# A change to a kernel

A Trainium2 kernel in raw Bass. Each change is traced through the code before it is run; then its result is given, and at the end why.

## The inputs

From the reference program:

~~~python
kernel_name = 'mk_gnn_preln_d2_gnn_r8_20d13c'
~~~

The reference program's inputs, by name, type and shape:

~~~text
x: float32 [1250, 512]
src: int32 [20000]
dst: int32 [20000]
L0_gnn_norm1_g: float32 [512]
L0_gnn_norm1_b: float32 [512]
L0_gnn_norm2_g: float32 [512]
L0_gnn_norm2_b: float32 [512]
L0_gnn_W_conv: float32 [512, 512]
L0_gnn_b_conv: float32 [512]
L0_gnn_Wq: float32 [512, 512]
L0_gnn_Wk: float32 [512, 512]
L0_gnn_Wv: float32 [512, 512]
L0_gnn_Wo: float32 [512, 512]
L0_gnn_proj: float32 [256, 64]
L1_gnn_eps: float32 []
L1_gnn_W1: float32 [512, 1024]
L1_gnn_b1: float32 [1024]
L1_gnn_g1: float32 [1024]
L1_gnn_be1: float32 [1024]
L1_gnn_W2: float32 [1024, 512]
L1_gnn_b2: float32 [512]
L1_gnn_g2: float32 [512]
L1_gnn_be2: float32 [512]
~~~

## The kernel

This version passes the check below. Parts that the changes do not touch are left out, as marked.

~~~python
from contextlib import ExitStack
import concourse.bass as bass
from concourse import mybir
F32 = mybir.dt.float32
F32R = mybir.dt.float32r
F16 = mybir.dt.float16
F8 = mybir.dt.float8e4
I32 = mybir.dt.int32
U8 = mybir.dt.uint8
ALU = mybir.AluOpType
ACT = mybir.ActivationFunctionType
AX = mybir.AxisListType
P = 128
KIB = 1024
N, D, HID, E = 1250, 512, 1024, 20000
# ... lines 16 to 20 left out
FB = D // P
HB = HID // P
CH = 125
NCH = E // CH
G = 8
Q = 4
W = 50
NW = N // W
CODES = T * W
BIG = 16
COLS = [(0, 418), (418, 416), (834, 416)]
NC = len(COLS)
# ... lines 33 to 35 left out
assert all(d * WIN_MUL >> WIN_SHIFT == d // W and d * TILE_MUL >> TILE_SHIFT == d // L for d in range(N))
assert NCH == 160 and L * T == N and W * NW == N and CODES <= 512 and BIG * CH <= 2048
PARAMS = [("n1g", FB), ("n1b", FB), ("n2g", FB), ("n2b", FB), ("bc", FB),
          ("b1", HB), ("g1", HB), ("be1", HB), ("b2", FB), ("g2", FB), ("be2", FB)]
NPAR = sum(n for _, n in PARAMS)
PAR0 = {}
# ... lines 42 to 48 stand in the diff
ATT = [name for slot in SLOTS for name in slot]
assert len(SLOTS) >= NW
def conv_order():
    out = [("A", f, 0) for f in range(FB)]
    for c in range(NC):
        if c + 1 < NC:
# ... lines 55 to 58 left out
A1_FIRST = [(f, c) for f in (0, 1) for c in range(NC)]
A1_REST = [(f, c) for c in range(NC) for f in (2, 3)]
def plan_banks():
    place, used = {}, [0] * 8
    def take(name, bank):
        place[name] = (bank, used[bank])
# ... lines 65 to 71 stand in the diff
        take(f"{kind}{f}{c}", n % 8)
    for n, (f, c) in enumerate(A1_FIRST):
        take(f"B{f}{c}", n)
    for i in range(T):
        take(f"x{i}", 6)
        take(f"g{i}", 7)
    for n, (f, c) in enumerate(A1_REST):
        take(f"B{f}{c}", n)
    n = 6
    for b in range(HB):
        for c in range(NC):
            take(f"Z{b}{c}", n % 8)
            n += 1
    n = 0
    for f in range(FB):
        for c in range(NC):
            take(f"U{f}{c}", n % 6)
            n += 1
        for j in range(3):
            take(f"out{f}{j}", 6 + (3 * f + j) % 2)
    return place
PLACE = plan_banks()
W1_AT = (3, 7)
OUT_TILES = [(0, 4), (4, 8), (8, 10)]
class Own:
    def __init__(self, eng, sem):
        self.eng, self.sem, self.n = eng, sem, 0
    def mark(self, ins):
        self.n += 1
        ins.then_inc(self.sem, 1)
        return self.n
    def after(self, n):
        self.eng.wait_ge(self.sem, n)
    def step(self, ins):
        self.after(self.mark(ins))
def gnn_kernel(nc, x, src, dst, params, eps, w_conv, wq, wk, wv, wo, proj, w1, w2, out):
    with ExitStack() as ctx:
        sems = {}
        def sem(name):
            if name not in sems:
                sems[name] = ctx.enter_context(nc.semaphore(name))
            return sems[name]
        def place(name, shape, dt, kib):
            pad = nc.sbuf_tensor(name + "_at", [P, int(kib * KIB)], U8)
            pad.__enter__()
            it = nc.sbuf_tensor(name, shape, dt)
            t = it.__enter__()
            it.__exit__(None, None, None)
            pad.__exit__(None, None, None)
            return t
# ... lines 122 to 125 left out
        ident = place("ident", [P, P], F32, 4.5)
        chunk_down = place("chunk_down", [NW, NCH], F32, 5)
        chunk_up = place("chunk_up", [NW, NCH], F32, 5.625)
        par = place("par", [P, NPAR], F32, 6.25)
        half2 = place("half2", [P, 2], F32, 6.5)
        minus_half = place("minus_half", [P, T], F32, 6.53125)
        win_of_lane = place("win_of_lane", [NW, 1], F32, 6.59375)
# ... lines 133 to 142 stand in the diff
        att255 = place("att255", [P, FB], F32, 7.5625)
        st_f = place("st_f", [P, HB, NC, 6], F32, 86.25)
        mv_f = place("mv_f", [P, HB, 2], F32, 86.84375)
        mv_row = place("mv_row", [L, T, 2], F32, 86.90625)
        bn_tmp = place("bn_tmp", [P, 2, HB], F32, 87)
        bn_s = place("bn_s", [P, HB], F32, 87.09375)
# ... lines 149 to 166 left out
        S = place("S", [CH, P, NCH + G], F16, 88)
# ... lines 168 to 181 left out
        edge = place("edge", [P, 2, 2, CH], I32, 196.25)
        quo = place("quo", [P, 2, 2, CH], I32, 198.25)
# ... lines 184 to 191 left out
        code = place("code", [CH, NCH + G], F32, 205.75)
        slo = place("slo", [CH, NCH + G], F16, 206.4375)
        sel = place("sel", [NW, 2, NCH], F32, 85)
# ... lines 195 to 210 left out
        w2_s, w2_hi, w2_lo = ([place(f"w2_{kind}{f}", [P, HB, P], F32 if kind == "s" else F32R, at)
                               for f, at in enumerate(ats)]
# ... lines 213 to 218 left out
        free = [sem(f"free{i}") for i in range(8)]
        def open_group(eng, name):
            bank, turn = PLACE[name]
            if turn:
                eng.wait_ge(free[bank], turn)
            return banks[bank]
        def close_group(ins, name):
            ins.then_inc(full[PLACE[name][0]], 1)
        def read_group(eng, name):
            bank, turn = PLACE[name]
            eng.wait_ge(full[bank], turn + 1)
            return banks[bank]
        def free_group(ins, name):
            ins.then_inc(free[PLACE[name][0]], 1)
# ... lines 233 to 242 left out
        def _(sp):
# ... lines 244 to 246 left out
            for a, d in enumerate((dst_t, src_t)):
                sp.dma_start(edge[0:NCH - P, a, 1, :], d[P:NCH, :]).then_inc(sem("d_edge"), 16)
# ... lines 249 to 253 left out
            sp.wait_ge(full[PLACE["V1"][0]], PLACE["V1"][1] + 1)
            sp.dma_start(wA[:], w_t(wq)).then_inc(sem("d_wA"), 16)
            sp.wait_ge(full[PLACE["K1"][0]], PLACE["K1"][1] + 1)
            sp.dma_start(wB[:], w_t(wo)).then_inc(sem("d_wB"), 16)
            sp.wait_ge(full[PLACE["Q1"][0]], PLACE["Q1"][1] + 1)
# ... lines 259 to 281 left out
            for j, (t0, t1) in enumerate(OUT_TILES):
                sp.wait_ge(sem("s_out"), 3 * (FB - 1) + j + 1)
                sp.dma_start(out_t[:, t0:t1, (FB - 1) * P:], x1[:, t0:t1, (FB - 1) * P:]).then_inc(sem("d_out"), 16)
            sp.wait_ge(sem("d_out"), 16 * (FB - 1 + len(OUT_TILES)))
        @block.gpsimd
        def _(pool):
# ... lines 288 to 290 left out
            own.step(pool.memset(ident[:], 0.0))
            pool.affine_select(out=ident[:], in_=ident[:], compare_op=ALU.not_equal, fill=1.0, base=0,
# ... lines 293 to 295 left out
            pool.iota(chunk_down[:], [[-1, NCH]], base=NCH, channel_multiplier=0,
                      allow_small_or_imprecise_dtypes=True).then_inc(c, 1)
            pool.iota(chunk_up[:], [[1, NCH]], base=1, channel_multiplier=0,
# ... lines 299 to 303 left out
            pool.memset(code[:, NCH:], -1e6).then_inc(c, 1)
            pool.memset(slo[:, NCH:], -1.0).then_inc(c, 1)
# ... lines 306 to 315 left out
            def inverse_root(dst_ap, var, tmp, width):
                own.step(pool.tensor_scalar(tmp, var, LN_EPS, None, ALU.add))
                own.step(pool.tensor_tensor(dst_ap, tmp, minus_half[0:var.shape[0], 0:width], ALU.pow))
            def row_scales(i, n, done):
                s, b, tmp = ln_s[:, i:i + n], ln_b[:, i:i + n], ln_tmp[:, 0, i:i + n]
                inverse_root(s, mv_row[:, i:i + n, 1], tmp, n)
                own.step(pool.tensor_tensor(ln_tmp[:, 1, i:i + n], mv_row[:, i:i + n, 0], s, ALU.mult))
                pool.tensor_scalar(b, ln_tmp[:, 1, i:i + n], -1.0, None, ALU.mult).then_inc(done, 1)
            def batch_scales(k, n, g, b, done):
                s, t = bn_s[:, k:k + n], bn_t[:, k:k + n]
                inverse_root(bn_tmp[:, 1, k:k + n], mv_f[:, k:k + n, 1], bn_tmp[:, 0, k:k + n], n)
                own.step(pool.tensor_tensor(s, bn_tmp[:, 1, k:k + n], g, ALU.mult))
                own.step(pool.tensor_tensor(bn_tmp[:, 0, k:k + n], mv_f[:, k:k + n, 0], s, ALU.mult))
                pool.tensor_tensor(t, b, bn_tmp[:, 0, k:k + n], ALU.subtract).then_inc(done, 1)
            def low_rows(i):
                pool.wait_ge(sem("s_hh"), i + 1)
                pool.tensor_tensor(hl[:, i, :], hring[:, i % HR, :], hh[:, i, :], ALU.subtract)\
                    .then_inc(sem("s_hl"), 1)
            for pair in range(T // 2):
                pool.wait_ge(sem("s_mv"), pair + 1)
                row_scales(2 * pair, 2, sem("s_rs"))
                if pair == 1:
                    pool.memset(ATlo_all[:].bitcast(I32), 0).then_inc(sem("s_atlo0"), 1)
                if pair:
                    low_rows(2 * pair - 2)
                    low_rows(2 * pair - 1)
            low_rows(T - 2)
            low_rows(T - 1)
            for slot in range(len(SLOTS) + 1):
                for name in (SLOTS[slot - 1] if slot else []):
                    if name in ("UK3", "UK7"):
                        h0 = 0 if name == "UK3" else 4
# ... lines 348 to 350 left out
                        for h in range(h0, h0 + 4):
                            pool.wait_ge(free[PLACE[f"UK{h}"][0]], PLACE[f"UK{h}"][1] + 1)
                            pool.tensor_scalar(kf[:, h % 4], kf[:, h % 4], 1.0 / 16, KEPS, ALU.mult, ALU.add)\
                                .then_inc(sem("s_kf"), 1)
                    if name[:2] == "UQ":
                        h = int(name[2])
                        pool.wait_ge(free[PLACE[name][0]], PLACE[name][1] + 1)
                        pool.tensor_scalar(qf[:, h % 2], qf[:, h % 2], 1.0 / 16, KEPS, ALU.mult, ALU.add)\
# ... lines 359 to 362 left out
            pool.tensor_tensor(wc_lo[:], wA[:], wc_hi[:].bitcast(F32), ALU.subtract).then_inc(sem("s_wc"), 1)
            n = 0
            for kind, f, ci in CONV:
                if kind == "A":
                    c0, w = COLS[ci]
                    pool.wait_ge(sem("s_agh"), n + 1)
                    pool.tensor_tensor(agg_lo[:, f, c0:c0 + w], aggf[:, n % 4, 0:w],
                                       agg_hi[:, f, c0:c0 + w].bitcast(F32), ALU.subtract)\
# ... lines 371 to 374 left out
            def add_rows(i):
                pool.wait_ge(sem("s_hb"), i + 1)
                pool.wait_ge(sem("s_hhb"), i + 1)
                pool.tensor_tensor(x1[:, i, :], x1[:, i, :], hring1[:, i % 3, :], ALU.add).then_inc(sem("s_x1h"), 1)
# ... lines 379 to 385 left out
            def low_agg1(order):
                nonlocal n
                for f, ci in order:
                    c0, w = COLS[ci]
                    pool.wait_ge(sem("s_agh1"), n + 1)
                    pool.tensor_tensor(agg_lo[:, f, c0:c0 + w], aggf[:, n % 4, 0:w],
                                       agg_hi[:, f, c0:c0 + w].bitcast(F32), ALU.subtract)\
# ... lines 393 to 396 left out
            def low_z(b):
                pool.wait_ge(sem("s_ah"), b + 1)
                pool.tensor_tensor(a_lo[:, b, :], zr[:, b % 2, :], a_hi[:, b, :].bitcast(F32), ALU.subtract)\
# ... lines 400 to 409 left out
        def _(act):
# ... lines 411 to 419 left out
            def rows_T(i):
                ps = read_group(act, f"hT{i}")
                free_group(copy(hT[:, :, i * L:(i + 1) * L],
# ... lines 423 to 546 left out
            def z_out(b, ci):
# ... lines 548 to 550 left out
                ps = read_group(act, f"Z{b}{ci}")
                ins = act.activation(zr[:, b % 2, c0:c0 + w], ps[:, 0:w], ACT.Identity, bias=pcol("b1", b))
                free_group(ins, f"Z{b}{ci}")
# ... lines 554 to 574 left out
            def u_out(f, ci):
                c0, w = COLS[ci]
                ps = read_group(act, f"U{f}{ci}")
                ins = act.activation(ur[:, f % 2, c0:c0 + w], ps[:, 0:w], ACT.Identity, bias=pcol("b2", f))
                free_group(ins, f"U{f}{ci}")
            def u_norm(f):
# ... lines 581 to 583 left out
                for t0, t1 in OUT_TILES:
                    act.activation(orr[:, f % 2, t0 * L:t1 * L], ur[:, f % 2, t0 * L:t1 * L], ACT.Relu,
# ... lines 586 to 597 left out
        def _(dve):
            own = Own(dve, sem("own_dve"))
            dve.wait_ge(sem("d_edge"), 64)
            own.mark(dve.tensor_scalar(quo[:, 0], edge[:, 0], float(WIN_MUL), None, ALU.mult))
            own.step(dve.tensor_scalar(quo[:, 1], edge[:, 1], float(TILE_MUL), None, ALU.mult))
            own.mark(dve.tensor_scalar(quo[:, 0], quo[:, 0], WIN_SHIFT, None, ALU.logical_shift_right))
            own.step(dve.tensor_scalar(quo[:, 1], quo[:, 1], TILE_SHIFT, None, ALU.logical_shift_right))
            own.mark(dve.scalar_tensor_tensor(code_r[:, 0], quo[:, 0], float(CODES - W), edge[:, 0], ALU.mult, ALU.add))
            own.mark(dve.scalar_tensor_tensor(code_r[:, 2], quo[:, 1], float(-L), edge[:, 1], ALU.mult, ALU.add))
            own.mark(dve.tensor_reduce(wm[:, 0, :], quo[:, 0], AX.X, ALU.min))
            own.step(dve.tensor_reduce(wm[:, 1, :], quo[:, 0], AX.X, ALU.max))
            dve.scalar_tensor_tensor(code_r[:, 1], quo[:, 1], float(W), code_r[:, 0], ALU.mult, ALU.add)\
               .then_inc(sem("s_prep"), 1)
            def row_stats(i):
                dve.wait_ge(sem(f"d_x{i // 2}"), 16)
                own.step(dve.bn_stats(st_row[:, i % 2, :], x_tile(i)))
                ins = dve.bn_aggr(mv_row[:, i, :], st_row[:, i % 2, :])
                if i % 2:
                    ins.then_inc(sem("s_mv"), 1)
            row_stats(0)
            row_stats(1)
            dve.wait_ge(sem("s_const"), NCONST)
            ps = read_group(dve, "codes")
            own.mark(dve.tensor_copy(code[:, 0:NCH], ps[0:CH, 0:NCH]))
            n_slo = dve.tensor_copy(slo[:, 0:NCH], ps[0:CH, NCH:2 * NCH])
            free_group(n_slo, "codes")
            ps = read_group(dve, "ranges")
            own.step(dve.tensor_scalar(sel[:, 0, :], ps[0:NW, 0:NCH], win_of_lane[:, 0:1], None, ALU.is_le))
            ins = dve.scalar_tensor_tensor(sel[:, 1, :], ps[0:NW, NCH:2 * NCH], win_of_lane[:, 0:1],
                                           sel[:, 0, :], ALU.is_ge, ALU.mult)
            free_group(ins, "ranges")
# ... lines 629 to 655 stand in the diff
                elif name[:2] == "UK":
                    h = int(name[2])
                    ps = read_group(dve, name)
                    own.mark(dve.tensor_reduce(kmax[:, h, :], ps[:].rearrange("p (n m) -> p n m", n=2), AX.X, ALU.max))
                    if h % 4 == 3:
                        own.after(own.n)
                        own.step(dve.tensor_tensor(kmax1[:, h - 3:h + 1], kmax[:, h - 3:h + 1, 0],
                                                   kmax[:, h - 3:h + 1, 1], ALU.max))
                        dve.sem_inc(sem("s_kmax"), 1)
                        dve.wait_ge(sem("s_kall"), h // 4 + 1)
                        for n in range(2):
                            ins = dve.scalar_tensor_tensor(nbk[:, h - 3:h + 1, n], diag[:, 1, h - 3:h + 1, n], -1.0,
                                                           kmaxall[:, h - 3:h + 1], ALU.mult, ALU.subtract)
                        ins.then_inc(sem("s_nbk"), 1)
                elif name[:2] == "UQ":
                    h = int(name[2])
                    ps = read_group(dve, name)
                    own.step(dve.tensor_reduce(qmax[:, h, :], ps[:].rearrange("p (n m) -> p n m", n=2), AX.X, ALU.max))
                    dve.scalar_tensor_tensor(nbq[:, h, :], diag[:, 0, h, :], -1.0, qmax[:, h, :],
                                             ALU.mult, ALU.subtract).then_inc(sem("s_nbq"), 1)
                elif name[0] == "O":
                    g = int(name[1])
                    ps = read_group(dve, name)[:, 0:4 * (DH + 1)].rearrange("p (h n d) -> p h n d", h=2, n=2)
                    z = zden[:, :, :].rearrange("p a (h n) -> p a h n", h=2)
                    own.step(dve.tensor_scalar(z[:, 0], ps[:, :, :, DH], KEPS, None, ALU.add))
                    own.step(dve.reciprocal(z[:, 1], z[:, 0]))
                    for h in range(2):
                        o = attn[:, :, (2 * g + h) * DH:(2 * g + h + 1) * DH]
                        zz = zden[:, 1, 2 * h:2 * h + 2].unsqueeze(2).broadcast_to([P, 2, DH])
                        ins = dve.tensor_tensor(o, ps[:, h, :, 0:DH], zz, ALU.mult)
                    free_group(ins, name)
                elif name[0] == "D":
                    c0, w = COLS[int(name[1])]
                    if name == "D0":
                        dve.wait_ge(full[PLACE["UQ7"][0]], PLACE["UQ7"][1] + 1)
                    ps = read_group(dve, name)
                    own.mark(dve.tensor_scalar(indb[:, c0:c0 + w], ps[:, 0:w], 1.0, None, ALU.min))
                    own.step(dve.tensor_scalar(rdb[:, c0:c0 + w], ps[:, 0:w], 1.0, None, ALU.max))
                    n_deg[0] = own.mark(dve.reciprocal(rdb[:, c0:c0 + w], rdb[:, c0:c0 + w]))
                    dve.sem_inc(free[PLACE[name][0]], 1)
                elif name[:2] == "WO":
                    g = 2 * int(name[2])
                    ps = read_group(dve, name)[:].rearrange("p (f n) -> p f n", f=2)
                    if g == 0:
                        own.step(dve.tensor_scalar(neg_bc[:], pcol("bc", 0, FB), -1.0, None, ALU.mult))
                    own.step(dve.tensor_copy(att255[:, g:g + 2], ps[:, :, MAXN - 1]))
                    for f in (g, g + 1):
                        dve.scalar_tensor_tensor(hT[:, f, 0:MAXN], ps[:, f - g, :], pcol("bc", f),
                                                 hT[:, f, 0:MAXN], ALU.add, ALU.add)
                        ins = own.mark(dve.tensor_scalar(hT[:, f, MAXN:], hT[:, f, MAXN:], att255[:, f:f + 1],
                                                   pcol("bc", f), ALU.add, ALU.add))
                    own.after(own.n)
                    dve.sem_inc(free[PLACE[name][0]], 1)
            n_deg = [0]
            def feature_stats(f, ci, ap, stat_block=None):
                return dve.bn_stats(st_f[:, stat_block if stat_block is not None else f, ci, :], ap)
            taken = dve.alloc_register("taken")
# ... lines 713 to 725 stand in the diff
                    with dve.Fori(dve.snap(built, min_val=0, max_val=NCH), dve.snap(need_r, min_val=G, max_val=NCH + G - 1),
                                  G) as c:
                        c = nc.s_assert_within(c, 0, NCH, skip_runtime_bounds_check_because=
                                               "a multiple of G below NCH + G - 1, and G divides NCH")
                        lanes(c)
                        dve.reg_add(built, built, G)
                dve.end_ifs()
                with dve.Fori(lo, hi, G) as i:
                    for j in range(G):
                        if j % Q == 0:
                            dve.reg_add(taken, taken, Q)
                            dve.wait_ge(sem("s_slot"), dve.snap(taken, min_val=Q, max_val=1 << 20))
                        ins = dve.tensor_scalar(ring[:, j, :], iota_code[0:CH], code[:, bass.ds(i + j, 1)],
                                                float(-CODES * t), ALU.subtract, ALU.is_equal)
                        if j % Q == Q - 1:
                            ins.then_inc(sem("s_hot"), 1)
                dve.reg_sub(span_r, hi_r, lo_r)
                if t == 0:
                    dve.wait_ge(sem("s_atlo0"), 1)
                with dve.If_lt(big_r, span_r):
                    dve.wait_ge(sem("s_at"), t + 1)
                    dve.tensor_tensor(ATlo[:, :, t * W:(t + 1) * W],
                                      banks[t % 2][0:L, 0:CODES].rearrange("p (a b) -> p a b", a=T),
                                      AT[:, :, t * W:(t + 1) * W], ALU.subtract, saturate=False)\
# ... lines 750 to 766 stand in the diff
                    own.after(own.n)
                    dve.sem_inc(sem("s_mv1"), 1)
                for name in (SLOTS[t - 1] if t else []):
                    attention(name)
            for slot in SLOTS[NW - 1:]:
# ... lines 772 to 777 left out
            def finish_agg():
                f, ci, k, mark = pend.pop(0)
                c0, w = COLS[ci]
                own.after(mark)
                if k >= 4:
                    dve.wait_ge(sem("s_agl"), k - 3)
                dve.scalar_tensor_tensor(aggf[:, k % 4, 0:w], indb[:, c0:c0 + w], bn_t[:, f:f + 1],
                                         tmpr[:, k % 2, 0:w], ALU.mult, ALU.add).then_inc(sem("s_agf"), 1)
            for kind, f, ci in CONV:
                c0, w = COLS[ci]
                name = f"{kind}{f}{ci}"
                if kind == "A":
                    ps = read_group(dve, name)
                    if n >= 2:
                        dve.wait_ge(sem("s_agf"), n - 1)
                    mark = own.mark(dve.scalar_tensor_tensor(tmpr[:, n % 2, 0:w], ps[:, 0:w], bn_s[:, f:f + 1],
                                                             rdb[:, c0:c0 + w], ALU.mult, ALU.mult))
                    pend.append((f, ci, n, mark))
                    n += 1
                    finish_agg()
                    dve.sem_inc(free[PLACE[name][0]], 1)
                else:
                    ps = read_group(dve, name)
                    ins = dve.scalar_tensor_tensor(hT[:, f, c0:c0 + w], ps[:, 0:w], neg_bc[:, f:f + 1],
                                                   hT[:, f, c0:c0 + w], ALU.max, ALU.add)
                    free_group(ins, name)
                    dve.wait_ge(free[PLACE[name][0]], PLACE[name][1] + 1)
                    own.mark(feature_stats(f, ci, hT[:, f, c0:c0 + w]))
            own.after(own.n)
            for f in range(FB):
                own.mark(dve.bn_aggr(mv_f[:, f, :], st_f[:, f].rearrange("p c s -> p (c s)")))
            own.after(own.n)
            dve.sem_inc(sem("s_mv2"), 1)
            dve.wait_ge(sem("s_bn2"), 1)
            for j in range(N // PIECE):
                for f in (2, 3):
                    y = hT[:, f, j * PIECE:(j + 1) * PIECE]
                    dve.tensor_scalar(y, y, bn_s[:, f:f + 1], bn_t[:, f:f + 1], ALU.mult, ALU.add)\
                       .then_inc(sem("s_ynd"), 1)
            def low_rows(i):
                dve.wait_ge(sem("s_hb"), i + 1)
                dve.wait_ge(sem("s_hhb"), i + 1)
                dve.tensor_tensor(hl[:, i, :], hring1[:, i % 3, :], hh[:, i, :], ALU.subtract)\
                   .then_inc(sem("s_hlb"), 1)
            dve.wait_ge(sem("d_par"), 64)
            own.mark(dve.tensor_scalar(eps1[:], eps_col[:], 1.0, None, ALU.add))
            for i in range(T):
                if i % 5 == 0:
                    dve.wait_ge(sem(f"d_x1{i // 5}"), 16)
                ps = read_group(dve, f"x{i}")
                ins = dve.tensor_tensor(x1[:, i, :], ps[0:L, :], x1[:, i, :], ALU.add)
                free_group(ins, f"x{i}")
                dve.wait_ge(free[6], PLACE[f"x{i}"][1] + 1)
                own.step(dve.bn_stats(st_row[:, i % 2, :], x1[:, i, :]))
# ... lines 832 to 834 left out
                if i - 2 in W1_AT:
                    half = W1_AT.index(i - 2)
                    dve.wait_ge(sem("s_w1h"), half + 1)
                    dve.tensor_tensor(w1_lo[:, 2 * half:2 * half + 2, :], w1_s[:],
                                      w1_hi[:, 2 * half:2 * half + 2, :].bitcast(F32), ALU.subtract)\
# ... lines 840 to 843 left out
            for k, (f, ci) in enumerate(A1_FIRST + A1_REST):
                c0, w = COLS[ci]
                if k == 0:
                    dve.wait_ge(free[7], PLACE["g9"][1] + 1)
                ps = read_group(dve, f"B{f}{ci}")
                if k >= 4:
                    dve.wait_ge(sem("s_agl1"), k - 3)
                ins = dve.scalar_tensor_tensor(aggf[:, k % 4, 0:w], hT[:, f, c0:c0 + w], eps1[:, 0:1],
                                               ps[:, 0:w], ALU.mult, ALU.add).then_inc(sem("s_agf1"), 1)
                dve.wait_ge(sem("s_agf1"), k + 1)
                dve.sem_inc(free[PLACE[f"B{f}{ci}"][0]], 1)
            def z_stats(b, ci):
                c0, w = COLS[ci]
                bank, turn = PLACE[f"Z{b}{ci}"]
                dve.wait_ge(free[bank], turn + 1)
                own.mark(feature_stats(b, ci, zr[:, b % 2, c0:c0 + w]))
# ... lines 860 to 862 left out
            def w2_low(f):
                dve.wait_ge(sem("s_w2h"), f + 1)
                dve.tensor_tensor(w2_lo[f][:], w2_s[f][:], w2_hi[f][:].bitcast(F32), ALU.subtract)\
# ... lines 866 to 876 left out
            for ci, (c0, w) in enumerate(COLS):
                dve.wait_ge(sem("s_a"), HB + ci)
                z, hi = zr[:, (HB - 1) % 2, c0:c0 + w], a_hi[:, HB - 1, c0:c0 + w]
                own.step(dve.tensor_copy(hi, z))
                dve.tensor_tensor(a_lo[:, HB - 1, c0:c0 + w], z, hi.bitcast(F32), ALU.subtract)\
# ... lines 882 to 889 stand in the diff
                    own.step(ins)
                    dve.sem_inc(free[PLACE[f"out{f}{j}"][0]], 1)
                    dve.sem_inc(sem("s_out"), 1)
            for f in range(FB):
                for ci in range(NC):
                    c0, w = COLS[ci]
# ... lines 896 to 909 stand in the diff
                return pe.matmul(o, l, r, start=start, stop=stop, skip_group_check=True)
            pe.wait_ge(sem("s_const"), NCONST)
            pe.wait_ge(sem("s_prep"), 1)
            rest = NCH - P
            ps = open_group(pe, "codes")
            for a, k in enumerate((1, 2)):
                pe.transpose(ps[0:CH, a * NCH:a * NCH + P], code_r[:, k, 0, :], ident[:])
                ins = pe.transpose(ps[0:CH, a * NCH + P:(a + 1) * NCH], code_r[0:rest, k, 1, :],
                                   ident[0:rest, 0:rest])
            close_group(ins, "codes")
            ps = open_group(pe, "ranges")
            for a in range(2):
                mm(ps[0:NW, a * NCH:a * NCH + P], wm[:, a, 0:1].broadcast_to([P, NW]), ident[:], True, True)
# ... lines 923 to 933 stand in the diff
                for f in range(FB):
                    ins = pe.transpose(ps[:, f * L:(f + 1) * L], rows[:, i % slots, f * P:(f + 1) * P], ident[0:L, 0:L])
                close_group(ins, name)
            hT_ready = [False]
            def released(name):
# ... lines 939 to 944 stand in the diff
                if name[0] in "VQK" and name[:2] not in ("KV", "QT") and not hT_ready[0]:
                    for i in range(3):
                        released(f"hT{i}")
                    hT_ready[0] = True
                if name == "PT":
                    pe.wait_ge(sem("d_par"), 64)
                    ps = open_group(pe, name)
                    for a in range(2):
                        pe.transpose(ps[:, a * P:(a + 1) * P], proj_d[:, a, :], ident[:])
                    ins = pe.transpose(ps[:, M:M + NPAR], par_r[:], ident[0:NPAR, 0:NPAR])
                elif name[0] == "V":
                    nt = int(name[1])
                    pe.wait_ge(sem("d_wA"), 16)
                    ps = open_group(pe, name)
                    for k in range(FB):
                        ins = mm(ps[:], hT[:, k, nt * P:(nt + 1) * P], wA[:, k, :], k == 0, k == FB - 1)
                elif name in ("Q0", "Q1", "K0", "K1"):
                    w, d, n = (wA, "d_wA", 32) if name[0] == "Q" else (wB, "d_wB", 16)
                    pe.wait_ge(sem(d), n)
                    ps = open_group(pe, name)
                    for j in range(2):
                        f = 2 * int(name[1]) + j
                        for k in range(FB):
                            ins = mm(ps[:, j * MAXN:(j + 1) * MAXN], w[:, k, f * P:(f + 1) * P], hT[:, k, 0:MAXN],
                                     k == 0, k == FB - 1)
                elif name[0] == "D" and name != "DG":
                    c0, w = COLS[int(name[1])]
# ... lines 972 to 977 stand in the diff
                elif name == "DG":
                    for q in ("Q0", "Q1", "K0", "K1"):
                        released(q)
                    ps = open_group(pe, name)
                    for a in range(2):
                        for f in range(FB):
                            for n in range(2):
                                c = 16 * a + 4 * f + n
                                ins = mm(ps[:, c:c + 3:2], sq[:, a, f, n * P:(n + 1) * P], half2[:], True, True)
                elif name[:2] in ("UQ", "UK"):
                    a, h = "QK".index(name[1]), int(name[2])
                    released(f"{name[1]}{h // 4}")
                    ps = open_group(pe, name)
                    p0 = DH * (h % 2)
                    for n in range(2):
                        ins = mm(ps[:, n * M:(n + 1) * M], tqk[p0:p0 + DH, a, h // 2, n * P:(n + 1) * P],
                                 projT[p0:p0 + DH, :], True, True)
                elif name[:2] == "KV":
                    g = int(name[2])
                    pe.wait_ge(sem("s_kf"), 2 * g + 2)
                    ps = open_group(pe, name)[:, 0:4 * (DH + 1)].rearrange("p (h m d) -> p h m d", h=2, m=2)
                    for j in range(2):
                        h = 2 * g + j
                        for m in range(2):
                            for n in range(2):
                                ins = mm(ps[:, j, m, :], kf[:, h % 4, n, m * P:(m + 1) * P], vaug[:, n, h, :],
                                         n == 0, n == 1)
                elif name[:2] == "QT":
                    h = int(name[2])
                    pe.wait_ge(sem("s_qf"), h + 1)
                    ps = open_group(pe, name)[:].rearrange("p (m n) -> p m n", m=2)
                    for m in range(2):
                        for n in range(2):
                            ins = pe.transpose(ps[:, m, n * P:(n + 1) * P], qf[:, h % 2, n, m * P:(m + 1) * P], ident[:])
                elif name[0] == "O":
                    g = int(name[1])
                    released(f"KV{g}")
                    released(f"QT{2 * g}")
                    released(f"QT{2 * g + 1}")
                    ps = open_group(pe, name)[:, 0:4 * (DH + 1)].rearrange("p (h n d) -> p h n d", h=2, n=2)
                    for j in range(2):
                        h = 2 * g + j
                        for n in range(2):
                            for m in range(2):
                                ins = mm(ps[:, j, n, :], qfT[:, h % 2, m, n * P:(n + 1) * P], kv[:, h, m, :],
                                         m == 0, m == 1)
                elif name[:2] == "AT":
                    nt = int(name[2])
                    released("O3")
                    ps = open_group(pe, name)
                    for f in range(FB):
                        ins = pe.transpose(ps[:, f * P:(f + 1) * P], attn[:, nt, f * P:(f + 1) * P], ident[:])
                elif name[:2] == "WO":
                    pe.wait_ge(sem("d_wB"), 32)
                    released("AT0")
                    released("AT1")
                    ps = open_group(pe, name)
                    for j in range(2):
                        f = 2 * int(name[2]) + j
                        for k in range(FB):
                            ins = mm(ps[:, j * MAXN:(j + 1) * MAXN], wB[:, k, f * P:(f + 1) * P], attnT[:, k, :],
                                     k == 0, k == FB - 1)
                close_group(ins, name)
            def accumulate(groups):
                for ps, pairs, _ in groups:
                    mm(ps, *pairs[0], True, False)
                with pe.If_lt(big_r, most_r):
                    for ps, _, extra in groups:
                        for l, r in extra:
                            mm(ps, l, r, False, False)
                pe.end_ifs()
                last = []
                for ps, pairs, _ in groups:
                    for n, (l, r) in enumerate(pairs[1:]):
                        ins = mm(ps, l, r, False, n == len(pairs) - 2)
                    last.append(ins)
                return last
            seen = pe.alloc_register("seen")
            lo_r, hi_r = pe.alloc_register("first_chunk_pe"), pe.alloc_register("last_chunk_pe")
# ... lines 1057 to 1067 stand in the diff
                    pe.wait_ge(sem("s_lo"), t - 1)
                ps = banks[t % 2]
                mm(ps[:, 0:CODES], ones16[0:CH, :], zeros16[0:CH, :], True, False)
                with pe.Fori(lo, hi, G) as i:
                    for j in range(G):
                        if j % Q == 0:
                            pe.reg_add(seen, seen, 1)
                            pe.wait_ge(sem("s_hot"), pe.snap(seen, min_val=1, max_val=1 << 20))
                        ins = mm(ps[:, 0:CODES], S[:, :, bass.ds(i + j, 1)].rearrange("e l c -> e (l c)"),
# ... lines 1077 to 1079 left out
                mm(ps[:, 0:1], ones16[0:CH, :], zeros16[0:CH, 0:1], False, True).then_inc(sem("s_win"), 1)
                for name in SLOTS[t]:
                    attention(name)
            for slot in SLOTS[NW:]:
                for name in slot:
                    attention(name)
            pe.wait_ge(sem("s_at"), NW)
            pe.wait_ge(sem("s_lo"), NW)
            pe.wait_ge(sem("s_hl"), T)
            def split3(ps, w, wts, acts, ks):
                (w_hi, w_lo), (x_hi, x_lo) = wts, acts
                n = 0
                for k in ks:
                    for a, b in ((w_hi, x_hi), (w_hi, x_lo), (w_lo, x_hi)):
                        ins = mm(ps[:, 0:w], a(k), b(k), n == 0, n == 3 * len(ks) - 1)
                        n += 1
                return ins
            def aggregate(kind, blocks, ci):
                c0, w = COLS[ci]
                groups = []
                for f in blocks:
                    ps, fs = open_group(pe, f"{kind}{f}{ci}"), slice(f * P, (f + 1) * P)
# ... lines 1102 to 1104 left out
                for f, ins in zip(blocks, accumulate(groups)):
                    close_group(ins, f"{kind}{f}{ci}")
            for kind, f, ci in CONV:
# ... lines 1108 to 1112 left out
                else:
                    pe.wait_ge(sem("s_wc"), 1)
                    pe.wait_ge(sem("s_agl"), FB * (ci + 1))
                    ps = open_group(pe, name)
# ... lines 1117 to 1119 left out
                    close_group(ins, name)
            first = A1_FIRST
            def agg1_rows(k):
                pe.wait_ge(sem("s_hlb"), k + 1)
                for f, ci in first:
                    c0, w = COLS[ci]
                    name = f"B{f}{ci}"
                    ps = open_group(pe, name) if k == 0 else banks[PLACE[name][0]]
                    fs = slice(f * P, (f + 1) * P)
                    mm(ps[:, 0:w], hh[:, k, fs], AT[:, k, c0:c0 + w], k == 0, False)
                    ins = mm(ps[:, 0:w], hl[:, k, fs], AT[:, k, c0:c0 + w], False, k == T - 1)
                    if k == T - 1:
                        close_group(ins, name)
            def agg1_extra():
                with pe.If_lt(big_r, most_r):
                    for f, ci in first:
                        c0, w = COLS[ci]
                        fs = slice(f * P, (f + 1) * P)
                        for k in range(T - 1):
                            for h in (hh, hl):
                                mm(banks[PLACE[f"B{f}{ci}"][0]][:, 0:w], h[:, k, fs], ATlo[:, k, c0:c0 + w], False, False)
                pe.end_ifs()
            def agg1_extra_last():
                pe.wait_ge(sem("s_hlb"), T)
                with pe.If_lt(big_r, most_r):
                    for f, ci in first:
                        c0, w = COLS[ci]
                        fs = slice(f * P, (f + 1) * P)
                        for h in (hh, hl):
                            mm(banks[PLACE[f"B{f}{ci}"][0]][:, 0:w], h[:, T - 1, fs], ATlo[:, T - 1, c0:c0 + w],
                               False, False)
                pe.end_ifs()
            for i in range(T):
                pe.wait_ge(sem("s_yna"), 2 * (i // 2 + 1))
                pe.wait_ge(sem("s_ynd"), 2 * (i // 2 + 1))
                ps = open_group(pe, f"x{i}")
                for f in range(FB):
                    ins = pe.transpose(ps[0:L, f * P:(f + 1) * P], hT[:, f, i * L:(i + 1) * L], ident[:])
                close_group(ins, f"x{i}")
# ... lines 1159 to 1168 left out
            for ci in range(NC):
                aggregate("B", (2, 3), ci)
            pe.wait_ge(sem("s_w1"), 2)
            for b in range(HB):
                for ci in range(NC):
                    c0, w = COLS[ci]
                    if b == 0:
                        pe.wait_ge(sem("s_agl1"), len(A1_FIRST) + 2 * (ci + 1))
                    ps = open_group(pe, f"Z{b}{ci}")
                    bs = slice(b * P, (b + 1) * P)
# ... lines 1179 to 1186 stand in the diff
                        ins = pe.transpose(ps[0:L, (i - t0) * P:(i - t0 + 1) * P],
                                           orr[:, f % 2, i * L:(i + 1) * L], ident[:])
                    close_group(ins, f"out{f}{j}")
            for f in range(FB):
                pe.wait_ge(sem("s_w2"), f + 1)
                if f == 0:
                    for k in range(HB):
                        for ci in range(NC):
# ... lines 1195 to 1199 left out
                            ps = open_group(pe, f"U{f}{ci}") if k == 0 else banks[PLACE[f"U{f}{ci}"][0]]
                            for n, (a, b) in enumerate(((w2_hi[0], a_hi), (w2_hi[0], a_lo), (w2_lo[0], a_hi))):
                                ins = mm(ps[:, 0:w], a[:, k, :], b[:, k, c0:c0 + w], k == n == 0, k == HB - 1 and n == 2)
                            if k == HB - 1:
                                close_group(ins, f"U{f}{ci}")
                    continue
                for ci in range(NC):
                    c0, w = COLS[ci]
                    ps = open_group(pe, f"U{f}{ci}")
# ... lines 1209 to 1217 stand in the diff
    from concourse import mybir as _mybir
    from concourse.bass_utils import run_bass_kernel_spmd as _run
    def get(name):
        return _np.ascontiguousarray(inputs[name])
    p0, p1 = "L0_gnn_", "L1_gnn_"
    names = [p0 + "norm1_g", p0 + "norm1_b", p0 + "norm2_g", p0 + "norm2_b", p0 + "b_conv",
# ... lines 1224 to 1238 left out
~~~

## The check

Each version is built for the chip and then run in the instruction-level simulator with its race detector on. The run must end, and the outputs must be finite and agree with the reference within bounds. A version can fail by a data race, a semaphore race, a deadlock, NaN or inf, wrong values, a read of memory that it has not written, or a refusal by the build. The simulator fills memory that was never written with NaN and refuses most reads of bytes that still belong to an earlier tile. The race detector takes semaphore waits and drains, with what follows from them, as order. Queue order serves between TensorE's matmuls and transposes, except in the row-tile case below; on another engine it does not order a compute instruction's write after an earlier compute instruction's read, whatever the distance. It also counts as data races, when nothing orders them, two engines on one PSUM bank and 32-partition quadrant, reads included; two matmuls from different row tiles of one tiling mode into one bank and quadrant; and two Pool instructions in which different Q7 cores both read or both write the same 16 partitions, the cores being counted from each operand's start partition. A wait on an engine's compute instruction covers its earlier compute instructions. Most reads of SBUF or PSUM bytes last written under another tensor's name are refused, padding included.

## Change 1, to the kernel above

~~~diff
--- before.py
+++ after.py
@@ -42,7 +42,7 @@
 for _n, _k in PARAMS:
     PAR0[_n] = sum(k for _, k in PARAMS[:len(PAR0)])
 SLOTS = [s.split() for s in (
-    "hT0 hT1", "hT2 hT3", "hT4 hT5 PT", "hT6 hT7 V0", "hT8 hT9 V1", "K0 K1", "Q0", "Q1 UK0", "UK1 DG", "UK2 UK3",
+    "hT0 hT1 SPAN", "hT2 hT3 PT", "hT4 hT5 V0", "hT6 hT7 V1", "hT8 hT9 K0", "K1", "Q0", "Q1 UK0", "UK1 DG", "UK2 UK3",
     "UQ0 UQ1", "KV0 KV1", "QT0 QT1 UK4", "UK5 UK6", "UK7 UQ2", "O0 UQ3", "KV2 KV3 QT2", "QT3 UQ4", "O1 UQ5",
     "QT4 UQ6", "QT5 UQ7", "O2", "QT6 QT7 D0", "O3 D1", "AT0 AT1", "D2", "WO0 WO1", "")]
 STATS_AT = 6
@@ -65,7 +65,6 @@
         used[bank] += 1
     take("codes", 2)
     take("ranges", 3)
-    take("rowranges", 4)
     for n, name in enumerate(ATT):
         take(name, 2 + n % 6)
     for n, (kind, f, c) in enumerate(CONV):
@@ -133,10 +132,10 @@
         eps1 = place("eps1", [P, 1], F32, 6.625)
         eps_col = place("eps_col", [P, 1], F32, 6.65625)
         tables = place("tables", [P, 1], F32, 7.625)
-        ranges = place("ranges", [1, NW, 2], I32, 6.6875)
+        ranges = place("ranges", [NW, 2], I32, 6.6875)
         most = place("most", [1, 1], I32, 6.90625)
         neg_bc = place("neg_bc", [P, FB], F32, 6.9375)
-        rng_f = place("rng_f", [1, 4, NW], F32, 7)
+        rng_f = place("rng_f", [NW, 4], F32, 7)
         red = place("red", [NW, 2], F32, 7.40625)
         wm = place("wm", [P, 2, 2], F32, 7.4375)
         st_row = place("st_row", [L, 2, 6], F32, 7.46875)
@@ -629,27 +628,26 @@
             dve.wait_ge(free[PLACE["ranges"][0]], PLACE["ranges"][1] + 1)
             own.step(dve.tensor_tensor(sel[:, 0, :], sel[:, 1, :], chunk_down[:], ALU.mult))
             own.step(dve.tensor_tensor(sel[:, 1, :], sel[:, 1, :], chunk_up[:], ALU.mult))
-            dve.tensor_reduce(red[:], sel[:], AX.X, ALU.max).then_inc(sem("s_red"), 1)
-            row_stats(2)
-            row_stats(3)
+            own.step(dve.tensor_reduce(red[:], sel[:], AX.X, ALU.max))
+            own.step(dve.tensor_scalar(rng_f[:, 0:1], red[:, 0:1], -1.0, float(NCH), ALU.mult, ALU.add))
+            own.step(dve.tensor_scalar(rng_f[:, 1:2], rng_f[:, 0:1], float(NCH - 1), None, ALU.min))
+            own.step(dve.scalar_tensor_tensor(rng_f[:, 2:3], rng_f[:, 1:2], 1.0, red[:, 1:2], ALU.add, ALU.max))
+            own.step(dve.tensor_copy(ranges[:], rng_f[:, 1:3]))
+            dve.sem_inc(sem("s_ranges"), 1)
+            dve.tensor_tensor(rng_f[:, 3:4], rng_f[:, 2:3], rng_f[:, 1:2], ALU.subtract).then_inc(sem("s_span"), 1)
             def lanes(c):
                 a = slo[:, bass.ds(c, G)].unsqueeze(1).broadcast_to([CH, P, G])
                 dve.tensor_tensor(S[:, :, bass.ds(c, G)], iota_lane[0:CH], a, ALU.is_equal)
             dve.wait_ge(free[PLACE["codes"][0]], PLACE["codes"][1] + 1)
             lanes(0)
-            ps = read_group(dve, "rowranges")
-            row = ps[0:1, 0:2 * NW].rearrange("p (a t) -> p a t", a=2)
-            own.step(dve.tensor_scalar(rng_f[:, 0, :], row[:, 0, :], -1.0, float(NCH), ALU.mult, ALU.add))
-            own.step(dve.tensor_scalar(rng_f[:, 1, :], rng_f[:, 0, :], float(NCH - 1), None, ALU.min))
-            own.step(dve.scalar_tensor_tensor(rng_f[:, 2, :], rng_f[:, 1, :], 1.0, row[:, 1, :], ALU.add, ALU.max))
-            own.mark(dve.tensor_copy(ranges[:, :, 0], rng_f[:, 1, :]))
-            own.mark(dve.tensor_copy(ranges[:, :, 1], rng_f[:, 2, :]))
-            own.step(dve.tensor_tensor(rng_f[:, 3, :], rng_f[:, 2, :], rng_f[:, 1, :], ALU.subtract))
-            ins = dve.tensor_reduce(most[:], rng_f[:, 3, :], AX.X, ALU.max)
-            free_group(ins, "rowranges")
             lanes(G)
+            def span():
+                ps = read_group(dve, "SPAN")
+                free_group(dve.tensor_reduce(most[:], ps[0:1, 0:NW], AX.X, ALU.max), "SPAN")
             def attention(name):
-                if name == "DG":
+                if name == "SPAN":
+                    span()
+                elif name == "DG":
                     ps = read_group(dve, name)
                     free_group(dve.tensor_copy(diag[:], ps[:, 0:32].rearrange("p (a h n) -> p a h n", a=2, h=HEADS)), name)
                     dve.wait_ge(free[PLACE["DG"][0]], PLACE["DG"][1] + 1)
@@ -713,13 +711,13 @@
             lo_r, hi_r = dve.alloc_register("first_chunk"), dve.alloc_register("last_chunk")
             span_r, big_r = dve.alloc_register("chunks_spanned"), dve.alloc_register("exact_chunks")
             dve.reg_mov(big_r, BIG)
+            dve.wait_ge(sem("s_ranges"), 1)
             dve.reg_mov(taken, 0)
             built = dve.alloc_register("lanes_built")
             need_r = dve.alloc_register("lanes_needed")
             dve.reg_mov(built, 2 * G)
-            dve.wait_ge(free[PLACE["rowranges"][0]], PLACE["rowranges"][1] + 1)
             for t in range(NW):
-                dve.load([lo_r, hi_r], ranges[0:1, t, :])
+                dve.load([lo_r, hi_r], ranges[t:t + 1, :])
                 lo, hi = dve.snap(lo_r, min_val=0, max_val=NCH - 1), dve.snap(hi_r, min_val=1, max_val=NCH)
                 dve.reg_add(need_r, hi_r, G - 1)
                 with dve.If_lt(built, need_r):
@@ -750,17 +748,19 @@
                        .then_inc(sem("s_lo"), 1)
                 with dve.Else():
                     dve.sem_inc(sem("s_lo"), 1)
-                for i in (4 + 2 * t, 5 + 2 * t):
+                for i in (2 + 2 * t, 3 + 2 * t):
                     if i < T:
                         row_stats(i)
-                if STATS_AT <= t < STATS_AT + FB * NC:
-                    f, ci = divmod(t - STATS_AT, NC)
-                    if t == STATS_AT:
+                for n in (2 * (t - STATS_AT), 2 * (t - STATS_AT) + 1):
+                    if not 0 <= n < FB * NC:
+                        continue
+                    f, ci = divmod(n, NC)
+                    if n == 0:
                         for i in range(T):
                             dve.wait_ge(free[PLACE[f"hT{i}"][0]], PLACE[f"hT{i}"][1] + 1)
                     c0, w = COLS[ci]
                     own.mark(feature_stats(f, ci, hT[:, f, c0:c0 + w]))
-                if t == STATS_AT + FB * NC:
+                if t == STATS_AT + FB * NC // 2:
                     own.after(own.n)
                     for f in range(FB):
                         own.mark(dve.bn_aggr(mv_f[:, f, :], st_f[:, f].rearrange("p c s -> p (c s)")))
@@ -882,8 +882,9 @@
                    .then_inc(sem("s_al_last"), 1)
             w2_low(1)
             dve.wait_ge(sem("s_x1h"), T)
-            def out_add(f):
-                for j, (t0, t1) in enumerate(OUT_TILES):
+            def out_add(f, pieces):
+                for j in pieces:
+                    t0, t1 = OUT_TILES[j]
                     ps = read_group(dve, f"out{f}{j}")
                     o = x1[:, t0:t1, f * P:(f + 1) * P]
                     ins = dve.tensor_tensor(o, ps[0:L, 0:(t1 - t0) * P].rearrange("p (t d) -> p t d", d=P), o, ALU.add)
@@ -896,14 +897,14 @@
                     bank, turn = PLACE[f"U{f}{ci}"]
                     dve.wait_ge(free[bank], turn + 1)
                     own.mark(feature_stats(f, ci, ur[:, f % 2, c0:c0 + w]))
-                    if f and ci == 1:
-                        out_add(f - 1)
+                    if f and ci:
+                        out_add(f - 1, ((0, 1), (2,))[ci - 1])
                 own.after(own.n)
                 dve.bn_aggr(mv_f[:, f, :], st_f[:, f].rearrange("p c s -> p (c s)")).then_inc(sem("s_mvu"), 1)
                 if f == 0:
                     w2_low(2)
                     w2_low(3)
-            out_add(FB - 1)
+            out_add(FB - 1, range(3))
         @block.tensor
         def _(pe):
             def mm(o, l, r, start, stop):
@@ -923,11 +924,6 @@
                 ins = mm(ps[0:NW, a * NCH + P:(a + 1) * NCH], wm[0:rest, a, 1:2].broadcast_to([rest, NW]),
                          ident[0:rest, 0:rest], True, True)
             close_group(ins, "ranges")
-            pe.wait_ge(sem("s_red"), 1)
-            ps = open_group(pe, "rowranges")
-            for a in range(2):
-                ins = mm(ps[0:1, a * NW:(a + 1) * NW], red[:, a:a + 1], ident[0:NW, 0:NW], True, True)
-            close_group(ins, "rowranges")
             def turn_rows(i, rows, slots, h_done, name):
                 pe.wait_ge(sem(h_done), i + 1)
                 ps = open_group(pe, name)
@@ -939,6 +935,10 @@
                 bank, turn = PLACE[name]
                 pe.wait_ge(free[bank], turn + 1)
             def attention(name):
+                if name == "SPAN":
+                    pe.wait_ge(sem("s_span"), 1)
+                    close_group(mm(open_group(pe, name)[0:1, 0:NW], rng_f[:, 3:4], ident[0:NW, 0:NW], True, True), name)
+                    return
                 if name[:2] == "hT":
                     turn_rows(int(name[2]), hring, HR, "s_h", name)
                     return
@@ -972,6 +972,9 @@
                     windows = -(-(c0 + w) // W)
                     pe.wait_ge(sem("s_at"), windows)
                     pe.wait_ge(sem("s_lo"), windows)
+                    if name == "D0":
+                        released("SPAN")
+                        pe.load([most_r], most[0:1, 0:1])
                     ps = open_group(pe, name)
                     ins = accumulate([(ps[:, 0:w], [(ones16[0:L, :], AT[:, k, c0:c0 + w]) for k in range(T)],
                                        [(ones16[0:L, :], ATlo[:, k, c0:c0 + w]) for k in range(T)])])[0]
@@ -1057,11 +1060,10 @@
             most_r, big_r = pe.alloc_register("most_chunks"), pe.alloc_register("exact_chunks_pe")
             pe.reg_mov(big_r, BIG)
             pe.reg_mov(seen, 0)
-            pe.wait_ge(free[PLACE["rowranges"][0]], PLACE["rowranges"][1] + 1)
-            pe.load([most_r], most[0:1, 0:1])
+            pe.wait_ge(sem("s_ranges"), 1)
             pe.sem_inc(sem("s_slot"), G)
             for t in range(NW):
-                pe.load([lo_r, hi_r], ranges[0:1, t, :])
+                pe.load([lo_r, hi_r], ranges[t:t + 1, :])
                 lo, hi = pe.snap(lo_r, min_val=0, max_val=NCH - 1), pe.snap(hi_r, min_val=1, max_val=NCH)
                 if t >= 2:
                     pe.wait_ge(sem("s_at"), t - 1)
@@ -1179,8 +1181,9 @@
                     ins = split3(ps, w, (lambda k: w1_hi[:, k, bs], lambda k: w1_lo[:, k, bs]),
                                  (lambda k: agg_hi[:, k, c0:c0 + w], lambda k: agg_lo[:, k, c0:c0 + w]), range(FB))
                     close_group(ins, f"Z{b}{ci}")
-            def out_rows(f):
-                for j, (t0, t1) in enumerate(OUT_TILES):
+            def out_rows(f, pieces):
+                for j in pieces:
+                    t0, t1 = OUT_TILES[j]
                     pe.wait_ge(sem("s_o"), 3 * f + j + 1)
                     ps = open_group(pe, f"out{f}{j}")
                     for i in range(t0, t1):
@@ -1209,9 +1212,9 @@
                     ins = split3(ps, w, (lambda k: w2_hi[f][:, k, :], lambda k: w2_lo[f][:, k, :]),
                                  (lambda k: a_hi[:, k, c0:c0 + w], lambda k: a_lo[:, k, c0:c0 + w]), range(HB))
                     close_group(ins, f"U{f}{ci}")
-                    if ci == 1:
-                        out_rows(f - 1)
-            out_rows(FB - 1)
+                    if ci:
+                        out_rows(f - 1, ((0, 1), (2,))[ci - 1])
+            out_rows(FB - 1, range(3))
 def kernel(**inputs):
     import numpy as _np
     import concourse.bacc as _bacc
~~~

### Trace

1. Hunks, in order.
 - `SLOTS`: adds SPAN in slot 0. PT moves to slot 1, V0 to 2, V1 to 3 and K0 to 4. Ten leading slots stay ten.
 - `plan_banks`: drops "rowranges" (bank 4). SPAN is ATT index 2.
 - Placement: `ranges` becomes [NW, 2] I32 and `rng_f` becomes [NW, 4] F32.
 - DVE preparation: chunk ranges are computed on 25 partitions straight from `red`. `s_ranges` and `s_span` are new and `s_red` goes. `row_stats(2)` and `row_stats(3)` go.
 - DVE `span()` reduces bank 4 into `most`.
 - DVE loop: waits on `s_ranges` and loads `ranges[t:t + 1, :]`. `row_stats` moves to (2+2t, 3+2t). The statistics run two per window.
 - `out_add`/`out_rows`: take pieces.
 - PE: the rowranges matmuls and the `s_red` wait go. A SPAN branch is added, the `most_r` load moves to D0, and `s_ranges` is awaited before the loop.

2. Banks. `2 + n % 6` gives hT0 bank 2 turn 1, hT1 bank 3 turn 1, SPAN bank 4 turn 0, and hT2 bank 5 turn 0. The turns are computed by one table for all engines, and PE opens names in SLOTS order. `open_group` for SPAN needs no wait at turn 0, since nothing used bank 4 before. hT0 needs `free[2]` at 1, which the codes copy gives. This is consistent. ACT's attention body is left out, so its treatment of SPAN is not visible.

3. New placement. `ranges` takes 8 bytes at 6.6875 KiB, where 200 bytes per partition stood before. `rng_f` takes 16 bytes at 7 KiB, where 400 stood. Both shrink, so no neighbour is reached.

4. Range arithmetic. Is each read ordered after its write? `red` is stepped, then columns 0, 1 and 2 of `rng_f` are each stepped, then `ranges` is copied by `own.step`, which waits on its own semaphore. `dve.sem_inc(sem("s_ranges"), 1)` follows that wait, so both loads see finished bytes. The subtraction into column 3 carries `s_span`, which PE awaits before the SPAN matmul. The operands are [25, 1] and the identity [25, 25], giving a [1, 25] row that `span()` reduces to a maximum. The values match the earlier computation.

5. `most`. Is it written before PE reads it? `released("SPAN")` waits for `free[4]` at 1, the increment on the tensor_reduce that writes `most`. The load precedes the first `accumulate`, that of D0. Later users such as `agg1_extra` and `aggregate` come after D0. The order holds.

6. Removed row_stats. Before, DVE ran tiles 0, 1, 2 and 3 ahead of the window loop. `if i % 2: ins.then_inc(sem("s_mv"), 1)` therefore brought `s_mv` to 2 before the loop began. Now only `row_stats(0)` and `row_stats(1)` run there, so `s_mv` is 1 at loop entry. Tiles 2 and 3 run in trip t = 0 at `for i in (2 + 2 * t, 3 + 2 * t)`. Does anything earlier in trip 0 depend on `s_mv` = 2?

7. DVE trip t = 0, in issue order: load the range; build further lanes if needed; the `Fori` over one-hots; `reg_sub(span_r, hi_r, lo_r)`; then

 `if t == 0: dve.wait_ge(sem("s_atlo0"), 1)`

 then the If/Else on `big_r`, and only then the row_stats pair. The wait sits outside the If, so it is unconditional.

8. Who raises `s_atlo0`? In Pool:

 `for pair in range(T // 2): pool.wait_ge(sem("s_mv"), pair + 1)`; `row_scales(...)`; `if pair == 1: pool.memset(ATlo_all...).then_inc(sem("s_atlo0"), 1)`.

 - Pair 0: waits `s_mv` >= 1, met by tile 1.
 - Pair 1: waits `s_mv` >= 2, and only then reaches the memset.

 The second `s_mv` increment comes from `row_stats(3)`, which stands in DVE's stream after the wait on `s_atlo0`. No Pool hunk moves the memset to pair 0.

9. Can the cycle be escaped? DVE's stream waits for `s_atlo0` = 1. Pool's stream waits for `s_mv` = 2. `s_mv` is raised only inside `row_stats`, and the shown loop issues tiles 2 and 3 after the wait. The other statistics raise other semaphores, such as `s_mv1`, `s_mv2` or `s_mvu`. Nothing depends on edge data or on which branch of the If is taken. An unseen second increment cannot be assumed. The Trainium skill's page on debugging hangs names an unsatisfiable set of semaphore waits as a usual cause of a hang, and this is one. The one-hot `Fori` before it may itself complete, as PE feeds `s_slot`. Both engines then stop.

10. Consequences. PE finishes window 0, transposes hT0 and hT1 if ACT delivers them, and runs SPAN. It then stalls in window 1 on `s_hot`, since DVE never builds window 1. DVE never reaches `span()` at t = 1. The kernel cannot end.

11. Remaining places, had the loop run. Row tiles 2..9 finish at t = 3. Slot 1 on PE would need hT2 and hT3, whose statistics come at t = 0. V0 in slot 2 waits on hT0..hT2, all transposed by slot 1. V1 reads columns 128..255, inside tiles 1 and 2.

12. Statistics. Trips 6..11 carry n = 0..11, and `t == STATS_AT + FB * NC // 2` is 12, after the last pair. At t = 6 DVE waits for all ten hT releases. These were issued by slot 4, so PE does not depend on that same DVE trip for them.

13. Output pieces. For f - 1, PE emits j = 0, 1 after ci = 1 and j = 2 after ci = 2. DVE reads j = 0, 1 and then 2, in the same order, and the last f takes `range(3)` on both. The bank turns for 6 and 7 keep the order of `plan_banks`, and `s_out` still counts three per f.

14. Weighing. The range path, SPAN and the output split are ordered. The moved `row_stats(2)`/`row_stats(3)` form a closed cycle: DVE on `s_atlo0`, Pool on `s_mv` >= 2. It is met in the first window on every schedule, before any output. The forecast is a deadlock.

Verdict before the run: it deadlocks (chance of passing: 3 in 100).

### Result

The version deadlocked.

~~~text
DeadlockException: Deadlock detected!
simulate(): machine quiescent with 19 timeline(s) still parked — deadlock:
  core 0 I-1197: parked on SemWait { wait: SyncWait { sync_type: semaphore, id: 143, ant_name: Some("s_atlo0"), wait_mode: sem_ge_imm, wait_value: Some(1), wait_reg: None }, receive_overhead_ns: 11 }
  core 0 I-134: parked on SemWait { wait: SyncWait { sync_type: semaphore, id: 141, ant_name: Some("s_mv"), wait_mode: sem_ge_imm, wait_value: Some(2), wait_reg: None }, receive_overhead_ns: 35 }
  core 0 I-556: parked on SemWait { wait: SyncWait { sync_type: semaphore, id: 142, ant_name: Some("s_rs"), wait_mode: sem_ge_imm, wait_value: Some(2), wait_reg: None }, receive_overhead_ns: 8 }
[cut]
~~~

## Trying a fix

Steps 8 and 9 found it: I-1197 is DVE waiting for `s_atlo0` at 1; I-134 is Pool waiting for `s_mv` at 2. I-556 waits for `s_rs` at 2, which Pool's second `row_scales` raises. Tiles 2 and 3 must precede DVE's wait.

~~~diff
--- before.py
+++ after.py
@@ -738,4 +738,7 @@
                         if j % Q == Q - 1:
                             ins.then_inc(sem("s_hot"), 1)
+                for i in (2 + 2 * t, 3 + 2 * t):
+                    if i < T:
+                        row_stats(i)
                 dve.reg_sub(span_r, hi_r, lo_r)
                 if t == 0:
@@ -749,7 +752,4 @@
                 with dve.Else():
                     dve.sem_inc(sem("s_lo"), 1)
-                for i in (2 + 2 * t, 3 + 2 * t):
-                    if i < T:
-                        row_stats(i)
                 for n in (2 * (t - STATS_AT), 2 * (t - STATS_AT) + 1):
                     if not 0 <= n < FB * NC:
~~~

In trip 0 `row_stats(3)` now raises `s_mv` to 2 ahead of the wait, so Pool reaches its memset and raises `s_atlo0`. Pool's memset keeps its place behind the reads of codes and ranges. Each `row_stats` still waits for its own load, and the steps still guard `st_row`. The left-out ACT code may hold a second fault, in its handling of SPAN or of the later tiles; nothing printed points to one. Chance of passing: 84 in 100.

The patched version passed the check.

The pass confirms that trip 0's one-hot `Fori` completes without tiles 2 and 3, and that their statistics can precede DVE's wait. The patched version was not run on a chip. The patch cures the fault and keeps the change's aim. In trips 0 to 3 it gives up running the If/Else, with its `s_lo` increment, ahead of `row_stats`. Both calls could instead go back before the loop, which would undo that line of the change.

## Why change 1 failed

The deciding rule, from the code: a wait cannot pass when its only possible increment lies behind it, directly or through another engine's in-order stream. Before the change, tiles 2 and 3 ran ahead of the window loop, which kept their increment in front of DVE's wait. A chip would hang too (not run); the Trainium skill's page on debugging hangs names unsatisfiable semaphore waits as a cause.

The trace in hindsight. The forecast was right, by the true cause. Steps 6 to 9 decided it, and the message shows the two waits that step 9 names.

Step 2 left ACT's handling of SPAN open and step 10 said "if ACT delivers them"; both rest on left-out lines. The deadlock does not settle the first doubt, but the patched version keeps SPAN and clears it in the simulator. The same pass supports steps 4, 5, 12 and 13 on the range path, `most`, the paired statistics and the output pieces. It also bears out step 9's remark that the one-hot `Fori` may complete, since the patched version raises `s_mv` to 2 only after it.

To carry over. When work that raises a semaphore is moved later, for example from before a loop into it, recount the semaphore at the place it left. Then follow every wait that now precedes the moved work through the other engine's in-order stream, to see whether it needs that increment.
